# A change to a kernel

A Trainium2 kernel in Tile. Each change is traced through the code before it is run; then its result is given, and at the end why.

## The inputs

The reference program's inputs, by name, type and shape:

~~~text
x: float32 [2, 1024, 256]
ctx_1024: float32 [2, 77, 256]
mask_Bx1xSxS2_bk1: bool [2, 1, 1024, 77]
mask_Bx1xSxS2_ik1: int32 [2, 1, 1024, 77]
mask_BxSxS2_ik1: int32 [2, 1024, 77]
mask_BxS2_bf1: bool [2, 77]
L0_xattn_Wq: float32 [256, 256]
L0_xattn_bq: float32 [256]
L0_xattn_Wk: float32 [256, 256]
L0_xattn_bk: float32 [256]
L0_xattn_Wv: float32 [256, 256]
L0_xattn_bv: float32 [256]
L0_xattn_Wo: float32 [256, 256]
L0_xattn_bo: float32 [256]
L0_ffn_gate_w: float32 [8, 256]
L0_ffn_gate_b: float32 [8]
L0_ffn_expert_w: float32 [8, 256, 256]
L0_ffn_expert_b: float32 [8, 256]
L1_xattn_wq: float32 [256, 256]
L1_xattn_wk: float32 [256, 256]
L1_xattn_wv: float32 [256, 256]
L1_xattn_wo: float32 [256, 256]
L1_xattn_bo: float32 [256]
L1_ffn_rhs: float32 [256, 256]
L2_xattn_gamma: float32 [256]
L2_xattn_beta: float32 [256]
L2_ffn_gate_weight: float32 [8, 256]
L2_ffn_e_score_correction_bias: float32 [8]
L2_ffn_gate_proj: float32 [8, 128, 256]
L2_ffn_up_proj: float32 [8, 128, 256]
L2_ffn_down_proj: float32 [8, 256, 128]
L3_xattn_Wq: float32 [256, 1024]
L3_xattn_Wk: float32 [256, 256]
L3_xattn_Wv: float32 [256, 256]
L3_xattn_Wo: float32 [1024, 256]
L3_xattn_rel_pos_bias: float32 [16, 768]
L3_ffn_router_w: float32 [256, 8]
L3_ffn_router_b: float32 [8]
L3_ffn_w1: float32 [8, 256, 1024]
L3_ffn_b1: float32 [8, 1024]
L3_ffn_w2: float32 [8, 1024, 256]
L3_ffn_b2: float32 [8, 256]
L3_ffn_ow1: float32 [256, 1024]
L3_ffn_ob1: float32 [1024]
L3_ffn_ow2: float32 [1024, 256]
L3_ffn_ob2: float32 [256]
~~~

## The kernel

This version passes the check below. Parts that the changes do not touch are left out, as marked.

~~~python
from contextlib import ExitStack
import concourse.bass as bass
import concourse.tile as tile
from concourse import bass_isa, mybir
from concourse._compat import with_exitstack
F32 = mybir.dt.float32
BF16 = mybir.dt.bfloat16
U8 = mybir.dt.uint8
I32 = mybir.dt.int32
U32 = mybir.dt.uint32
AF = mybir.ActivationFunctionType
ALU = mybir.AluOpType
AX = mybir.AxisListType
PSUM = bass.MemoryType.PSUM
DRAM = bass.MemoryType.DRAM
P = 128
D = 256
KC = D // P
NB, S = 2, 1024
NT = NB * S
G, J = 4, 4
GT = P * J
L = 77
H = 16
HD = 16
E = 8
CAP = 320
HID = 1024
INTER = 128
RELW = S + L - 1
MAXREL = 768
EPS = 1e-5
MASKED = -1e30
MAGIC = 12582912.0
C_ID, C_TRI, C_BLK16, C_BLK64, C_EYE8, C_LT8, C_LT4, C_E320, C_TRASH, C_END = (
    0, 128, 256, 264, 266, 330, 394, 410, 418, 434
)
@with_exitstack
def tile_layers(ctx: ExitStack, tc: tile.TileContext, a: dict, out: bass.AP):
    nc = tc.nc
    cp = ctx.enter_context(tc.tile_pool(name="const", bufs=1))
    xp = ctx.enter_context(tc.tile_pool(name="xs", bufs=1))
    wp = ctx.enter_context(tc.tile_pool(name="w", bufs=6))
    work = ctx.enter_context(tc.tile_pool(name="work", bufs=2))
    st = ctx.enter_context(tc.tile_pool(name="st", bufs=3))
    ps2 = ctx.enter_context(tc.tile_pool(name="ps2", bufs=2, space=PSUM))
    ps1 = ctx.enter_context(tc.tile_pool(name="ps1", bufs=4, space=PSUM))
    dp = ctx.enter_context(tc.tile_pool(name="dram", bufs=1, space=DRAM))
    def pbig(name):
        return ps2.tile([P, 2, 512], F32, tag="p2", name=name)
    def pone(name):
        return ps1.tile([P, 512], F32, tag="p1", name=name)
    cst = cp.tile([P, C_END], F32, name="cst")
    nc.sync.dma_start(cst, a["consts"])
    ident = cst[:, C_ID : C_ID + P]
    xs = []
    for g in range(G):
        xg = xp.tile([P, J, D], F32, name=f"x{g}")
        nc.sync.dma_start(
            xg.rearrange("p j d -> p (j d)"),
            a["x"][g * GT : (g + 1) * GT, :].rearrange("(p j) d -> p (j d)", j=J),
        )
        xs.append(xg)
    ctxT = cp.tile([P, KC, NB, L], F32, name="ctxT")
    nc.sync.dma_start(ctxT, a["ctxT"].rearrange("(c p) b k -> p c b k", p=P))
    ctxn = cp.tile([L, NB, D], F32, name="ctxn")
    nc.sync.dma_start(ctxn, a["ctxn"].rearrange("b k d -> k b d"))
    neghalf = cp.tile([P, J], F32, name="neghalf")
    nc.gpsimd.memset(neghalf, -0.5)
    identb = cp.tile([P, P], BF16, name="identb")
    nc.vector.tensor_copy(identb, ident)
    ones = cp.tile([P, P], F32, name="ones")
    nc.gpsimd.memset(ones, 1.0)
    def rowvec(name, n=D, parts=P):
        t = cp.tile([parts, n], F32, name=f"r_{name}")
        nc.sync.dma_start(t, a[name].partition_broadcast(parts))
        return t
    def weight(shape, name):
        return wp.tile(shape, F32, tag="w", name=name)
    def load_square(dst, name):
        nc.sync.dma_start(dst, a[name].rearrange("(c p) n -> p c n", p=P))
    def layernorm(x, out_tile, name):
        stats = st.tile([P, J, 6], F32, tag="bns", name=f"bns_{name}")
        mv = st.tile([P, J, 2], F32, tag="mv", name=f"mv_{name}")
        rstd = st.tile([P, J], F32, tag="rstd", name=f"rstd_{name}")
        for j in range(J):
            nc.vector.bn_stats(stats[:, j, :], x[:, j, :])
            nc.vector.bn_aggr(mv[:, j, :], stats[:, j, :])
        nc.gpsimd.tensor_scalar(rstd, mv[:, :, 1], EPS, None, ALU.add)
        nc.gpsimd.tensor_tensor(rstd, rstd, neghalf, ALU.pow)
        for j in range(J):
            nc.vector.tensor_scalar(
                out_tile[:, j, :], x[:, j, :], mv[:, j, 0:1], rstd[:, j : j + 1],
                ALU.subtract, ALU.mult,
            )
    def normed(g, name, transposed=True):
        xn = work.tile([P, J, D], F32, tag="xn", name=f"xn_{name}")
        layernorm(xs[g], xn, name)
        if not transposed:
            return xn, None
        xnT = work.tile([P, KC, GT], F32, tag="xnT", name=f"xnT_{name}")
        pt = pbig(f"pxnT_{name}")
        for c in range(KC):
            for j in range(J):
                nc.tensor.transpose(
                    pt[:, c, j * P : (j + 1) * P], xn[:, j, c * P : (c + 1) * P], ident
                )
            if c == 0:
                nc.scalar.copy(xnT[:, c, :], pt[:, c, :])
            else:
                nc.vector.tensor_copy(xnT[:, c, :], pt[:, c, :])
        return xn, xnT
    def small_logits(xnT, w, name):
        pl = pone(f"pl_{name}")[:, : J * E].rearrange("p (j e) -> p j e", e=E)
        for j in range(J):
            for kc in range(KC):
                nc.tensor.matmul(
                    pl[:, j, :], xnT[:, kc, j * P : (j + 1) * P], w[:, kc, :],
                    start=(kc == 0), stop=(kc == KC - 1),
                )
        return pl
    def top_mask(v, n, k, name):
        lt = cst[:, C_LT8 : C_LT8 + 64] if n == 8 else cst[:, C_LT4 : C_LT4 + 16]
        lt = lt.rearrange("p (e i) -> p e i", i=n).unsqueeze(1).to_broadcast([P, J, n, n])
        other = v.unsqueeze(2).to_broadcast([P, J, n, n])
        this = v.unsqueeze(3).to_broadcast([P, J, n, n])
        gt = st.tile([P, J, n, n], F32, tag="tm_gt", name=f"gt_{name}")
        eq = st.tile([P, J, n, n], F32, tag="tm_eq", name=f"eq_{name}")
        rank = st.tile([P, J, n], F32, tag="tm_rank", name=f"rank_{name}")
        for j in range(J):
            nc.vector.tensor_tensor(gt[:, j], other[:, j], this[:, j], ALU.is_gt)
            nc.vector.tensor_tensor(eq[:, j], other[:, j], this[:, j], ALU.is_equal)
            nc.vector.tensor_tensor(eq[:, j], eq[:, j], lt[:, j], ALU.mult)
        nc.vector.tensor_tensor(gt, gt, eq, ALU.add)
        nc.vector.tensor_reduce(rank, gt, AX.X, ALU.add)
        m = st.tile([P, J, n], F32, tag="tm_m", name=f"m_{name}")
        nc.vector.tensor_scalar(m, rank, float(k), None, ALU.is_lt)
        return m
    def bc(v, n):
        return v.unsqueeze(len(v.shape)).to_broadcast([*v.shape, n])
    def load_mask(pool, name):
        t = pool.tile([P, G, J * L], a[name].dtype, name=name)
        nc.sync.dma_start(t, a[name].rearrange("(g p j) k -> p g (j k)", p=P, j=J))
        return t
    def mask_bias(mb, mask, op):
        for g in range(G):
            nc.vector.tensor_scalar(mb[:, g], mask[:, g], 0.0, MASKED, op, ALU.mult)
        return mb.rearrange("p g (j k) -> p g j k", k=L)
    def pipelined(n, *stages):
        for step in range(n + len(stages) - 1):
            for k, stage in enumerate(stages):
                if 0 <= step - k < n:
                    stage(step - k)
    def softmax16(s, scale, name):
        mx = st.tile([P, H], F32, tag="mx", name=f"mx_{name}")
        nc.vector.tensor_reduce(mx, s, AX.X, ALU.max)
        nc.gpsimd.tensor_tensor(s, s, bc(mx, L), ALU.subtract)
        nc.scalar.activation(s, s, AF.Exp, scale=scale)
        sm = st.tile([P, H], F32, tag="sm", name=f"sm_{name}")
        nc.vector.tensor_reduce(sm, s, AX.X, ALU.add)
        nc.vector.reciprocal(sm, sm)
        nc.gpsimd.tensor_tensor(s, s, bc(sm, L), ALU.mult)
    def transposed4(s, pool, name, n):
        pt = pone(f"pPT_{name}")[:L, :]
        for i in range(4):
            nc.tensor.transpose(pt[:, i * P : (i + 1) * P], s[:, i, :], ident)
        t = pool.tile([L, 4, P], F32, tag="PT", name=f"PT_{name}")
        tf = t.rearrange("k i q -> k (i q)")
        if n % 2 == 0:
            nc.scalar.copy(tf, pt)
        else:
            nc.vector.tensor_copy(tf, pt)
        return t
    def attention(lay, wnames, bo, mb, bq=None, bk=None, bv=None):
        w4 = weight([P, 4, KC, D], f"w_{lay}")
        for i, n in enumerate(wnames):
            load_square(w4[:, i], n)
        wq, wk, wv, wo = (w4[:, i] for i in range(4))
        bo_r = rowvec(bo)
        if bq is not None:
            bcol = cp.tile([P, 2, KC], F32, name=f"bcol_{lay}")
            with nc.allow_non_contiguous_dma(reason="two bias vectors by partition"):
                for i, n in enumerate((bq, bk)):
                    nc.sync.dma_start(bcol[:, i, :], a[n].rearrange("(c p) -> p c", p=P))
            bv_r = rowvec(bv, parts=L)
        with tc.tile_pool(name=f"at_{lay}", bufs=2) as ap:
            kblk, vblk = [], []
            for b in range(NB):
                pk = pone(f"pk_{lay}{b}")[:, : KC * L].rearrange("p (c k) -> p c k", k=L)
                for c in range(KC):
                    for kc in range(KC):
# ... lines 192 to 195 left out
                kT = ap.tile([P, KC, L], F32, tag="kT", name=f"kT_{lay}{b}")
# ... lines 197 to 203 left out
                kb = ap.tile([P, KC, E, L], F32, tag="kblk", name=f"kblk_{lay}{b}")
# ... lines 205 to 215 left out
                v = ap.tile([L, KC, 8, HD], F32, tag="v", name=f"v_{lay}{b}")
# ... lines 217 to 221 left out
                vb = ap.tile([L, KC, 8, 8, HD], F32, tag="vblk", name=f"vblk_{lay}{b}")
# ... lines 223 to 230 left out
            def queries(it):
# ... lines 232 to 238 left out
                qT = ap.tile([P, KC, GT], F32, tag="qT", name=f"qT_{lay}{g}")
                for c in range(KC):
# ... lines 241 to 246 left out
                    if bq is not None:
                        nc.scalar.activation(
                            qT[:, c, :], pq, AF.Identity, bias=bcol[:, 0, c : c + 1]
                        )
                    else:
                        nc.scalar.copy(qT[:, c, :], pq)
                qTs[g] = qT
            def scores(it):
                g, j = divmod(it, J)
                n = f"{lay}{g}{j}"
                s = ap.tile([P, H, L], F32, tag="s", name=f"s_{n}", bufs=3)
                for c in range(KC):
                    sc = pbig(f"psc_{n}{c}")
                    for i in range(2):
                        nc.tensor.matmul(
                            sc[:, i, : 4 * L], qTs[g][:, c, j * P : (j + 1) * P],
                            kblk[g // 2][:, c, 4 * i : 4 * i + 4, :].rearrange("p h k -> p (h k)"),
                            start=True, stop=True,
                        )
                    nc.vector.tensor_tensor(
                        s[:, 8 * c : 8 * c + 8, :].rearrange("p (i h) k -> p i h k", h=4),
                        sc[:, :, : 4 * L].rearrange("p i (h k) -> p i h k", k=L),
                        mb[:, g, j, :].unsqueeze(1).unsqueeze(1).to_broadcast([P, 2, 4, L]),
                        ALU.add,
                    )
                softmax16(s, 1.0 / HD**0.5, n)
                ss[it] = s
            def values(it):
                g, j = divmod(it, J)
                n, s = f"{lay}{g}{j}", ss.pop(it)
                pc = pone(f"pc_{n}")[:, : KC * P].rearrange("p (c q) -> p c q", q=P)
                for q4 in range(4):
                    pt = transposed4(s[:, 4 * q4 : 4 * q4 + 4, :], ap, f"{n}{q4}", q4)
                    for i in range(4):
                        c, h = divmod(4 * q4 + i, 8)
                        nc.tensor.matmul(
                            pc[:, c, :], vblk[g // 2][:, c, h].rearrange("k h d -> k (h d)"),
                            pt[:, i, :], start=(h == 0), stop=(h == 7),
                        )
                cT = ap.tile([P, KC, P], F32, tag="cT", name=f"cT_{n}")
                nc.scalar.copy(cT, pc)
                po = pone(f"po_{n}")[:, :D]
                for c in range(KC):
                    nc.tensor.matmul(
                        po, cT[:, c, :], wo[:, c, :], start=(c == 0), stop=(c == KC - 1)
                    )
                nc.vector.tensor_tensor(xs[g][:, j, :], xs[g][:, j, :], po, ALU.add)
            pipelined(G * J, queries, scores, values)
    def layer0_attention():
        attention(
            "a0", ["L0_xattn_Wq", "L0_xattn_Wk", "L0_xattn_Wv", "L0_xattn_Wo"], "L0_xattn_bo",
            mask_bias(mb0, mask0, ALU.not_equal), "L0_xattn_bq", "L0_xattn_bk", "L0_xattn_bv",
        )
    def layer0_ffn():
        ew = []
        for half in range(2):
            t = weight([P, KC, 4, D], f"ew{half}")
            for c in range(KC):
                nc.sync.dma_start(
                    t[:, c],
                    a["L0_ffn_expert_w"][4 * half : 4 * half + 4, c * P : (c + 1) * P, :]
                    .rearrange("e p o -> p e o"),
                )
            ew.append(t.rearrange("p c e o -> p c (e o)"))
        gw = cp.tile([P, KC, E], F32, name="gw0")
        nc.sync.dma_start(gw, a["gate0T"].rearrange("(c p) e -> p c e", p=P))
        gb = rowvec("L0_ffn_gate_b", E)
        eb = cp.tile([E, D], F32, name="eb0")
        nc.sync.dma_start(eb, a["L0_ffn_expert_b"])
        for g in range(G):
            n = f"f0{g}"
            _, xnT = normed(g, n)
            pl = small_logits(xnT, gw, n)
            lg = st.tile([P, J, E], F32, tag="lg", name=f"lg_{n}")
            nc.vector.tensor_tensor(
                lg, pl, gb.unsqueeze(1).to_broadcast([P, J, E]), ALU.add
            )
            keep = top_mask(lg, E, 2, n)
            mx = st.tile([P, J], F32, tag="gmx", name=f"gmx_{n}")
            nc.vector.tensor_reduce(mx, lg, AX.X, ALU.max)
            nc.vector.tensor_tensor(lg, lg, bc(mx, E), ALU.subtract)
            nc.scalar.activation(lg, lg, AF.Exp)
            nc.vector.tensor_tensor(lg, lg, keep, ALU.mult)
            nc.vector.tensor_reduce(mx, lg, AX.X, ALU.add)
            nc.vector.reciprocal(mx, mx)
            gate = st.tile([P, J, E], F32, tag="gate", name=f"gate_{n}")
            nc.vector.tensor_tensor(gate, lg, bc(mx, E), ALU.mult)
            pg = pone(f"pgT_{n}")[:E, :]
            for j in range(J):
                nc.tensor.transpose(pg[:, j * P : (j + 1) * P], gate[:, j, :], ident)
            gT = st.tile([E, J, P], F32, tag="gT", name=f"gT_{n}", bufs=2)
            nc.scalar.copy(gT.rearrange("e j p -> e (j p)"), pg)
            for j in range(J):
                x = xs[g][:, j, :]
                pb = pone(f"pb_{n}{j}")[:, :D]
                nc.tensor.matmul(pb, gT[:, j, :], eb, start=True, stop=True)
                nc.vector.tensor_tensor(x, x, pb, ALU.add)
                for half in range(2):
                    pe = pbig(f"pe_{n}{j}{half}")
                    for i in range(2):
                        for kc in range(KC):
                            nc.tensor.matmul(
                                pe[:, i, :], xnT[:, kc, j * P : (j + 1) * P],
                                ew[half][:, kc, i * 512 : (i + 1) * 512],
                                start=(kc == 0), stop=(kc == KC - 1),
                            )
                    for e in range(4):
                        nc.vector.scalar_tensor_tensor(
                            x, pe[:, e // 2, (e % 2) * D : (e % 2) * D + D],
                            gate[:, j, 4 * half + e : 4 * half + e + 1], x, ALU.mult, ALU.add,
                        )
    def layer1_attention():
        attention(
            "a1", ["L1_xattn_wq", "L1_xattn_wk", "L1_xattn_wv", "L1_xattn_wo"], "L1_xattn_bo",
            mask_bias(mask1.bitcast(F32), mask1, ALU.is_equal),
        )
    def quantize(dst, src, rs, tmp, vector_scale):
        if vector_scale:
            nc.vector.tensor_tensor(tmp, src, rs, ALU.mult)
            nc.vector.tensor_scalar(tmp, tmp, 127.0, -127.0, ALU.min, ALU.max)
            nc.vector.tensor_scalar(tmp, tmp, MAGIC, None, ALU.add)
        else:
            nc.vector.tensor_scalar(tmp, src, rs, 127.0, ALU.mult, ALU.min)
            nc.vector.tensor_scalar(tmp, tmp, -127.0, MAGIC, ALU.max, ALU.add)
        nc.vector.tensor_scalar(dst, tmp, MAGIC, None, ALU.subtract)
    def layer1_ffn():
        with tc.tile_pool(name="q8", bufs=2) as qp:
            rw = weight([P, KC, D], "rhs")
            load_square(rw, "L1_ffn_rhs")
            am = qp.tile([P, KC, D], F32, name="rhs_am", bufs=1)
            nc.gpsimd.partition_all_reduce(
                am.rearrange("p c n -> p (c n)"), rw.rearrange("p c n -> p (c n)"), P,
                bass_isa.ReduceOp.absmax,
            )
            rsc = qp.tile([P, D], F32, name="rhs_scale", bufs=1)
            nc.vector.tensor_tensor(rsc, am[:, 0, :], am[:, 1, :], ALU.max)
            nc.vector.tensor_scalar(rsc, rsc, 1e-12, 1.0 / 127.0, ALU.max, ALU.mult)
            rrs = qp.tile([P, D], F32, name="rhs_rs", bufs=1)
            nc.vector.reciprocal(rrs, rsc)
            rq = qp.tile([P, KC, D], BF16, name="rhs_q", bufs=1)
            quantize(
                rq, rw, rrs.unsqueeze(1).to_broadcast([P, KC, D]), am, True
            )
            for g in range(G):
                n = f"f1{g}"
                xn, _ = normed(g, n, transposed=False)
                lsc = st.tile([P, J], F32, tag="lsc", name=f"lsc_{n}")
                lrs = st.tile([P, J], F32, tag="lrs", name=f"lrs_{n}")
                nc.vector.tensor_reduce(lsc, xn, AX.X, ALU.max, apply_absolute_value=True)
                nc.vector.tensor_scalar(lsc, lsc, 1e-12, 1.0 / 127.0, ALU.max, ALU.mult)
                nc.vector.reciprocal(lrs, lsc)
                lq = qp.tile([P, J, D], BF16, tag="lq", name=f"lq_{n}")
                for j in range(J):
                    quantize(lq[:, j, :], xn[:, j, :], lrs[:, j : j + 1], xn[:, j, :], False)
                lqT = qp.tile([P, KC, J, P], BF16, tag="lqT", name=f"lqT_{n}")
                for c in range(KC):
                    pt = ps1.tile([P, J, P], BF16, tag="p1", name=f"plq_{n}{c}")
                    for j in range(J):
                        nc.tensor.transpose(pt[:, j, :], lq[:, j, c * P : (c + 1) * P], identb)
                    nc.scalar.copy(lqT[:, c], pt)
                for j in range(J):
                    x = xs[g][:, j, :]
                    pa = pone(f"pa_{n}{j}")[:, :D]
                    for kc in range(KC):
# ... lines 411 to 414 left out
                    y = qp.tile([P, D], F32, tag="y8", name=f"y8_{n}{j}")
# ... lines 416 to 419 left out
    def layer2_attention():
        mb = mask_bias(mask2.bitcast(F32), mask2, ALU.is_equal)
        gamma, beta = rowvec("L2_xattn_gamma"), rowvec("L2_xattn_beta")
        with tc.tile_pool(name="a2", bufs=2) as ap:
            ss, sums = {}, {}
            def scores(g):
# ... lines 426 to 437 left out
                s = ap.tile([P, J, L], F32, tag="s2", name=f"s_{n}")
                nc.vector.tensor_tensor(s, sc, mb[:, g], ALU.add)
                mx = st.tile([P, J], F32, tag="mx2", name=f"mx_{n}")
# ... lines 441 to 443 left out
                sm = st.tile([P, J], F32, tag="sm2", name=f"sm_{n}")
# ... lines 445 to 447 left out
            def values(g):
                n, b, sm = f"a2{g}", g // 2, sums.pop(g)
                pt = transposed4(ss.pop(g), ap, n, 0)
                o = ap.tile([P, J, D], F32, tag="o2", name=f"o_{n}")
                for j in range(J):
                    po = pone(f"po_{n}{j}")[:, :D]
                    nc.tensor.matmul(po, pt[:, j, :], ctxn[:, b, :], start=True, stop=True)
                    nc.scalar.activation(o[:, j, :], po, AF.Copy, scale=sm[:, j : j + 1])
                layernorm(o, o, f"{n}o")
                nc.gpsimd.tensor_tensor(
                    o, o, gamma.unsqueeze(1).to_broadcast([P, J, D]), ALU.mult
                )
                nc.gpsimd.tensor_tensor(xs[g], xs[g], o, ALU.add)
            pipelined(G, scores, values)
    def layer2_ffn():
# ... lines 463 to 469 left out
        gw = cp.tile([P, KC, E], F32, name="gw2")
        nc.sync.dma_start(gw, a["router2T"].rearrange("(c p) e -> p c e", p=P))
        gb = rowvec("L2_ffn_e_score_correction_bias", E)
        with tc.tile_pool(name="f2", bufs=2) as fp:
            for g in range(G):
# ... lines 475 to 477 left out
                sc = st.tile([P, J, E], F32, tag="sc", name=f"sc_{n}")
# ... lines 479 to 481 left out
                ch = st.tile([P, J, E], F32, tag="ch", name=f"ch_{n}")
# ... lines 483 to 486 left out
                gs = st.tile([P, J, 4], F32, tag="gs", name=f"gs_{n}")
# ... lines 488 to 491 left out
                cw = st.tile([P, J, E], F32, tag="cw", name=f"cw_{n}")
                nc.vector.tensor_tensor(cw, sc, keep, ALU.mult)
                tot = st.tile([P, J], F32, tag="tot", name=f"tot_{n}")
# ... lines 495 to 498 left out
                hT = fp.tile([P, E, GT], F32, tag="hT", name=f"hT_{n}")
                for e in range(E):
# ... lines 501 to 507 left out
                    sg = fp.tile([P, GT], F32, tag="sg", name=f"sg_{n}{e}")
# ... lines 509 to 527 left out
    KV = 4
    HD3 = 64
    def rope(dst_halves, ps, cos, sin, pool, parts, heads, name):
        t1 = pool.tile([parts, heads, HD3], F32, tag=f"r1_{heads}", name=f"r1_{name}")
        t2 = pool.tile([parts, heads, HD3], F32, tag=f"r2_{heads}", name=f"r2_{name}")
# ... lines 533 to 542 left out
        for dst in dst_halves:
            nc.gpsimd.tensor_tensor(dst, t1, t2, ALU.add)
    def layer3_attention():
# ... lines 546 to 552 left out
        with tc.tile_pool(name="a3", bufs=2) as ap, tc.tile_pool(name="a3c", bufs=1) as c3:
            cs = c3.tile([P, 2, 2, J, HD3], F32, name="cs")
# ... lines 555 to 560 left out
            csk = c3.tile([L, 2, HD3], F32, name="csk")
            nc.sync.dma_start(csk, a["ropek"].rearrange("i k d -> k i d"))
            m3 = c3.tile([P, NB, L], U8, name="m3")
            nc.sync.dma_start(m3, a["mask3"].partition_broadcast(P))
            mb3 = c3.tile([P, NB, L], F32, name="mb3")
            nc.vector.tensor_scalar(mb3, m3, 0.0, MASKED, ALU.is_equal, ALU.mult)
            kblk, vs = [], []
            for b in range(NB):
# ... lines 569 to 574 left out
                kd = c3.tile([L, KV, 2, HD3], F32, tag="kd", name=f"kd{b}")
# ... lines 576 to 585 left out
                kT = c3.tile([P, KV, L], F32, tag="kT3", name=f"kT3{b}")
                nc.scalar.copy(kT, pkT)
                kb = c3.tile([P, KV, 2, L], F32, name=f"kblk3{b}")
# ... lines 589 to 601 left out
                v = c3.tile([L, D], F32, name=f"v3{b}")
# ... lines 603 to 606 left out
            def queries(it):
# ... lines 608 to 611 left out
                rb = ap.tile([P, H, L], F32, tag="rb", name=f"rb_{n}")
# ... lines 613 to 627 left out
                q = ap.tile([P, H, HD3], F32, tag="q3", name=f"q_{n}")
# ... lines 629 to 633 left out
                qT = ap.tile([P, 8, P], F32, tag="qT3", name=f"qT_{n}")
# ... lines 635 to 643 left out
            def scores(it):
                g, j = divmod(it, J)
                n, qT, rb = f"a3{g}{j}", qTs.pop(it), rbs.pop(it)
                s = ap.tile([P, H, L], F32, tag="s3", name=f"s_{n}")
# ... lines 648 to 666 left out
            def values(it):
                g, j = divmod(it, J)
                n, s = f"a3{g}{j}", ss.pop(it)
                pc = pbig(f"pc_{n}").rearrange("p i (c q) -> p (i c) q", q=P)
                for q4 in range(4):
                    pt = transposed4(s[:, 4 * q4 : 4 * q4 + 4, :], ap, f"{n}{q4}", q4)
                    for i in range(4):
                        c, half = divmod(4 * q4 + i, 2)
                        nc.tensor.matmul(
                            pc[half * HD3 : (half + 1) * HD3, c, :],
                            vs[g // 2][:, q4 * HD3 : (q4 + 1) * HD3], pt[:, i, :],
                            start=True, stop=True,
                        )
                cT = ap.tile([P, 8, P], F32, tag="cT3", name=f"cT_{n}")
                nc.scalar.copy(cT[:, 0:4], pc[:, 0:4])
                nc.vector.tensor_copy(cT[:, 4:8], pc[:, 4:8])
                po = pone(f"po_{n}")[:, :D]
                for c in range(8):
                    nc.tensor.matmul(
                        po, cT[:, c, :], wo[:, c, :], start=(c == 0), stop=(c == 7)
                    )
                nc.vector.tensor_tensor(xs[g][:, j, :], xs[g][:, j, :], po, ALU.add)
            pipelined(G * J, queries, scores, values)
    NSLOT = E * CAP
    buf = dp.tile([NSLOT + NT, D], F32, name="buf")
    ybuf = dp.tile([NSLOT, D], F32, name="ybuf")
    def clear_slots():
        zero = cp.tile([P, D], F32, name="zero")
        nc.gpsimd.memset(zero, 0.0)
        nc.sync.dma_start(
            buf[:NSLOT, :].rearrange("(p r) d -> p r d", p=P),
            zero.unsqueeze(1).to_broadcast([P, NSLOT // P, D]),
        )
    def layer3_ffn():
        rw = cp.tile([P, KC, E], F32, name="rw3")
# ... lines 702 to 707 left out
        NH = HID // P
        b1c = cp.tile([P, E + 1, NH], F32, name="b1c")
# ... lines 710 to 715 left out
        carry = cp.tile([P, E], F32, name="carry")
        nc.vector.memset(carry, 0.0)
        valid = cp.tile([P, G, J], F32, name="valid")
        islot = cp.tile([P, 2, G, J], U32, name="islot")
        def relu_bias(dst, src, b1, i):
            if i % 2 == 0:
                nc.scalar.activation(dst, src, AF.Relu, bias=b1)
            else:
                nc.vector.tensor_scalar(dst, src, b1, 0.0, ALU.add, ALU.max)
        with tc.tile_pool(name="f3", bufs=2) as fp:
            for g in range(G):
# ... lines 727 to 729 left out
                lg = st.tile([P, J, E], F32, tag="lg", name=f"lg_{n}")
                nc.vector.tensor_tensor(lg, pl, rb.unsqueeze(1).to_broadcast([P, J, E]), ALU.add)
                hot = top_mask(lg, E, 1, n)
                tot = st.tile([P, E], F32, tag="tot3", name=f"tot_{n}")
# ... lines 734 to 740 left out
                rank = st.tile([P, J, E], F32, tag="rank3", name=f"rank3_{n}")
# ... lines 742 to 747 left out
                r = st.tile([P, J], F32, tag="r3", name=f"r_{n}")
# ... lines 749 to 752 left out
                first = st.tile([P, J], F32, tag="first3", name=f"first_{n}")
# ... lines 754 to 772 left out
                inv = st.tile([P, J], F32, tag="inv3", name=f"inv_{n}")
                nc.vector.tensor_scalar(inv, v, -1.0, 1.0, ALU.mult, ALU.add)
                hT = fp.tile([P, NH, GT], F32, tag="hT3", name=f"hT_{n}")
# ... lines 776 to 783 left out
                for j in range(J):
# ... lines 785 to 791 left out
                    y = fp.tile([P, D], F32, tag="yo3", name=f"yo_{n}{j}")
# ... lines 793 to 796 left out
            R = CAP // 80
            for e in range(E):
# ... lines 799 to 802 left out
                b2 = fp.tile([P, D], F32, tag="b2", name=f"b2_{e}")
                nc.sync.dma_start(b2, a["L3_ffn_b2"][e].partition_broadcast(P))
                xe = fp.tile([80, R, D], F32, tag="xe", name=f"xe_{e}")
# ... lines 806 to 809 left out
                xT = fp.tile([P, KC, CAP], F32, tag="xT3", name=f"xT_{e}")
# ... lines 811 to 818 left out
                hT = fp.tile([P, NH, GT], F32, tag="hT3", name=f"hTe_{e}")
# ... lines 820 to 827 left out
                ye = fp.tile([P, 3, D], F32, tag="ye", name=f"ye_{e}")
                for m in range(3):
                    rows = min(P, CAP - m * P)
                    po = pone(f"poe_{e}{m}")[:rows, :D]
                    for h in range(NH):
# ... lines 833 to 835 left out
                        )
                    nc.vector.tensor_tensor(ye[:rows, m, :], po, b2[:rows], ALU.add)
                y0 = e * CAP
                nc.sync.dma_start(
                    ybuf[y0 : y0 + 2 * P, :].rearrange("(m p) d -> p m d", p=P), ye[:, 0:2, :]
                )
                nc.sync.dma_start(ybuf[y0 + 2 * P : y0 + CAP, :], ye[: CAP - 2 * P, 2, :])
            for g in range(G):
                for j in range(J):
                    x = xs[g][:, j, :]
                    yt = fp.tile([P, D], F32, tag="yt", name=f"yt_{g}{j}", bufs=4)
                    nc.gpsimd.indirect_dma_start(
                        out=yt, out_offset=None, in_=ybuf,
                        in_offset=bass.IndirectOffsetOnAxis(
                            ap=islot[:, 0, g, j : j + 1], axis=0
                        ),
                    )
# ... lines 853 to 855 left out
    with tc.tile_pool(name="masks", bufs=1) as mp:
        mask0, mask1, mask2 = (load_mask(mp, f"mask{i}") for i in range(3))
        mb0 = mp.tile([P, G, J * L], F32, name="mb0")
# ... lines 859 to 867 left out
    for g in range(G):
        nc.sync.dma_start(
            out[g * GT : (g + 1) * GT, :].rearrange("(p j) d -> p (j d)", j=J),
            xs[g].rearrange("p j d -> p (j d)"),
        )
def _constants(np):
    c = np.zeros((P, C_END), np.float32)
    p = np.arange(P)
    c[:, C_ID : C_ID + P] = np.eye(P)
    c[:, C_TRI : C_TRI + P] = p[:, None] < p[None, :]
    c[:, C_BLK16 : C_BLK16 + 8] = p[:, None] // 16 == np.arange(8)
    c[:, C_BLK64 : C_BLK64 + 2] = p[:, None] // 64 == np.arange(2)
    c[:, C_EYE8 : C_EYE8 + 64] = np.eye(8).reshape(-1)
    for at, n in ((C_LT8, 8), (C_LT4, 4)):
        i = np.arange(n)
        c[:, at : at + n * n] = (i[None, :] < i[:, None]).reshape(-1)
    c[:, C_E320 : C_E320 + E] = CAP * np.arange(E)
    token = GT * np.arange(G)[None, :, None] + J * p[:, None, None] + np.arange(J)[None, None, :]
    c[:, C_TRASH : C_TRASH + G * J] = E * CAP + token.reshape(P, G * J)
    return c
def _rope(np):
    inv = 1.0 / np.float32(10000.0) ** (np.arange(0, 64, 2, dtype=np.float32) / np.float32(64))
    f = np.repeat(np.outer(np.arange(S, dtype=np.float32), inv.astype(np.float32)), 2, axis=-1)
    sign = np.where(np.arange(64) < 32, -1.0, 1.0).astype(np.float32)
    return np.stack([np.cos(f), np.sin(f) * sign]).astype(np.float32)
def _laid_out(np, given):
    i = {k: np.asarray(v) for k, v in given.items()}
    o = {k: v for k, v in i.items() if k[0] == "L"}
    o["x"] = i["x"].reshape(NT, D)
    ctx = i["ctx_1024"][:, ::-1]
    o["ctxn"] = ctx
    o["ctxT"] = ctx.transpose(2, 0, 1)
    o["mask0"] = i["mask_Bx1xSxS2_bk1"][..., ::-1].reshape(NT, L)
    o["mask1"] = i["mask_Bx1xSxS2_ik1"][..., ::-1].reshape(NT, L)
    o["mask2"] = i["mask_BxSxS2_ik1"][..., ::-1].reshape(NT, L)
    o["mask3"] = i["mask_BxS2_bf1"][:, ::-1]
    o["gate0T"] = o.pop("L0_ffn_gate_w").T
# ... lines 905 to 908 left out
    rel = o.pop("L3_xattn_rel_pos_bias")
    past = RELW - (L - 1) - MAXREL
    o["relbias"] = np.concatenate(
        [rel[:, L - 1 : 0 : -1], rel, np.repeat(rel[:, -1:], past, axis=1)], axis=1
    )
    rope = _rope(np)
    o["ropeq"] = rope
    o["ropek"] = rope[:, L - 1 :: -1]
    o["consts"] = _constants(np)
    return {k: np.ascontiguousarray(v) for k, v in o.items()}
def kernel(**inputs):
    import numpy as np
    import concourse.bacc as bacc
    from concourse.bass_utils import run_bass_kernel_spmd
    arrays = {f"in_{k}": v for k, v in _laid_out(np, inputs).items()}
    nc = bacc.Bacc("TRN2", target_bir_lowering=False, num_devices=1)
    aps = {
        k[3:]: nc.dram_tensor(k, v.shape, mybir.dt.from_np(v.dtype), kind="ExternalInput").ap()
        for k, v in arrays.items()
    }
    out = nc.dram_tensor("out_x", (NT, D), F32, kind="ExternalOutput").ap()
    with tile.TileContext(nc) as tc:
        tile_layers(tc, aps, out)
    r = run_bass_kernel_spmd(nc, [arrays], core_ids=[0])
    return r.results[0]["out_x"].reshape(NB, S, D)
~~~

## The check

Each version is built for the chip and then run in the instruction-level simulator with its race detector on. The run must end, and the outputs must be finite and agree with the reference within bounds. A version can fail by a data race, a semaphore race, a deadlock, NaN or inf, wrong values, a read of memory that it has not written, or a refusal by the build. The simulator fills memory that was never written with NaN and refuses most reads of bytes that still belong to an earlier tile. Tile gives a tile its slot at its first write; tiles of one tag take their slots in the order in which the code first writes them, while other ready work may be reordered; a deadlock over slots is found when the kernel is built.

## Change 1, to the kernel above

~~~diff
--- before.py
+++ after.py
@@ -32,9 +32,10 @@
 EPS = 1e-5
 MASKED = -1e30
 MAGIC = 12582912.0
-C_ID, C_TRI, C_BLK16, C_BLK64, C_EYE8, C_LT8, C_LT4, C_E320, C_TRASH, C_END = (
-    0, 128, 256, 264, 266, 330, 394, 410, 418, 434
+C_ID, C_TRI, C_BLK16, C_BLK64, C_EYE8, C_LT8, C_LT4, C_E320, C_TRASH, C_E2048, C_TILE, C_END = (
+    0, 128, 256, 264, 266, 330, 394, 410, 418, 434, 442, 482
 )
+NTILE = 2 * NT // P + E
 @with_exitstack
 def tile_layers(ctx: ExitStack, tc: tile.TileContext, a: dict, out: bass.AP):
     nc = tc.nc
@@ -71,6 +72,8 @@
     nc.vector.tensor_copy(identb, ident)
     ones = cp.tile([P, P], F32, name="ones")
     nc.gpsimd.memset(ones, 1.0)
+    onesb = cp.tile([P, P], BF16, name="onesb")
+    nc.gpsimd.memset(onesb, 1.0)
     def rowvec(name, n=D, parts=P):
         t = cp.tile([parts, n], F32, name=f"r_{name}")
         nc.sync.dma_start(t, a[name].partition_broadcast(parts))
@@ -119,7 +122,7 @@
                     start=(kc == 0), stop=(kc == KC - 1),
                 )
         return pl
-    def top_mask(v, n, k, name):
+    def ranks(v, n, name):
         lt = cst[:, C_LT8 : C_LT8 + 64] if n == 8 else cst[:, C_LT4 : C_LT4 + 16]
         lt = lt.rearrange("p (e i) -> p e i", i=n).unsqueeze(1).to_broadcast([P, J, n, n])
         other = v.unsqueeze(2).to_broadcast([P, J, n, n])
@@ -133,9 +136,153 @@
             nc.vector.tensor_tensor(eq[:, j], eq[:, j], lt[:, j], ALU.mult)
         nc.vector.tensor_tensor(gt, gt, eq, ALU.add)
         nc.vector.tensor_reduce(rank, gt, AX.X, ALU.add)
+        return rank
+    def top_mask(v, n, k, name):
         m = st.tile([P, J, n], F32, tag="tm_m", name=f"m_{name}")
-        nc.vector.tensor_scalar(m, rank, float(k), None, ALU.is_lt)
+        nc.vector.tensor_scalar(m, ranks(v, n, name), float(k), None, ALU.is_lt)
         return m
+    class Dispatch:
+        def __init__(self, lay):
+            self.lay = lay
+            self.rows = dp.tile([E * NT, D], F32, name=f"rows_{lay}")
+            self.answers = dp.tile([NTILE * P, D], F32, name=f"answers_{lay}")
+            self.carry = cp.tile([P, E], F32, name=f"carry_{lay}")
+            nc.vector.memset(self.carry, 0.0)
+            self.hot = cp.tile([P, 2, G, J, E], F32, name=f"hot_{lay}")
+            self.rank = cp.tile([P, 2, G, J], F32, name=f"rank_{lay}")
+            self.gate = cp.tile([P, 2, G, J], F32, name=f"gate_{lay}")
+            self.at = cp.tile([P, 2, G, J], U32, name=f"at_{lay}")
+        def send(self, g, rank8, xn):
+            n = f"{self.lay}{g}"
+            hot = self.hot
+            for i in range(2):
+                nc.vector.tensor_scalar(hot[:, i, g], rank8, float(i), None, ALU.is_equal)
+            both = st.tile([P, J, E], F32, tag="both", name=f"both_{n}")
+            nc.vector.tensor_tensor(both, hot[:, 0, g], hot[:, 1, g], ALU.add)
+            tot = st.tile([P, E], F32, tag="totd", name=f"tot_{n}")
+            nc.vector.tensor_reduce(tot, both.rearrange("p j e -> p e j"), AX.X, ALU.add)
+            pr = pone(f"pr_{n}")[:, :E]
+            nc.tensor.matmul(pr, cst[:, C_TRI : C_TRI + P], tot, start=True, stop=False)
+            nc.tensor.matmul(pr, ones, self.carry, start=False, stop=True)
+            nc.vector.tensor_tensor(self.carry, self.carry, tot, ALU.add)
+            before = st.tile([P, J, E], F32, tag="before", name=f"before_{n}")
+            nc.vector.tensor_copy(before[:, 0, :], pr)
+            for j in range(1, J):
+                nc.vector.tensor_tensor(
+                    before[:, j, :], before[:, j - 1, :], both[:, j - 1, :], ALU.add
+                )
+            sel = st.tile([P, 2, J, E], F32, tag="sel", name=f"sel_{n}")
+            base = st.tile([P, 2, J], F32, tag="base", name=f"base_{n}")
+            nc.vector.tensor_tensor(
+                sel, hot[:, :, g],
+                before.unsqueeze(1).to_broadcast([P, 2, J, E]), ALU.mult,
+            )
+            nc.vector.tensor_reduce(self.rank[:, :, g], sel, AX.X, ALU.add)
+            nc.vector.tensor_tensor(
+                sel, hot[:, :, g],
+                cst[:, C_E2048 : C_E2048 + E].unsqueeze(1).unsqueeze(1)
+                .to_broadcast([P, 2, J, E]), ALU.mult,
+            )
+            nc.vector.tensor_reduce(base, sel, AX.X, ALU.add)
+            to = st.tile([P, 2, J], U32, tag="to", name=f"to_{n}")
+            nc.vector.tensor_tensor(to, base, self.rank[:, :, g], ALU.add)
+            for j in range(J):
+                for i in range(2):
+                    nc.gpsimd.indirect_dma_start(
+                        out=self.rows,
+                        out_offset=bass.IndirectOffsetOnAxis(ap=to[:, i, j : j + 1], axis=0),
+                        in_=xn[:, j, :], in_offset=None,
+                    )
+        def plan(self, scale):
+            n = self.lay
+            pc = pone(f"pcnt_{n}")[:, :E]
+            nc.tensor.matmul(pc, ones, self.carry, start=True, stop=True)
+            nt = st.tile([P, E], F32, tag="nt", name=f"nt_{n}")
+            nc.vector.tensor_scalar(nt, pc, 1.0 / P, 63.5 / P, ALU.mult, ALU.add)
+            nc.vector.tensor_scalar(nt, nt, MAGIC, MAGIC, ALU.add, ALU.subtract)
+            lt = cst[:, C_LT8 : C_LT8 + 64].rearrange("p (e i) -> p e i", i=E)
+            pre = st.tile([P, E, E], F32, tag="pre", name=f"pre_{n}")
+            nc.vector.tensor_tensor(pre, lt, nt.unsqueeze(1).to_broadcast([P, E, E]), ALU.mult)
+            first = cp.tile([P, E], F32, name=f"first_{n}")
+            nc.vector.tensor_reduce(first, pre, AX.X, ALU.add)
+            last = st.tile([P, E], F32, tag="last", name=f"last_{n}")
+            nc.vector.tensor_tensor(last, first, nt, ALU.add)
+            tile_ = cst[:1, C_TILE : C_TILE + NTILE]
+            past = st.tile([1, NTILE, E], F32, tag="past", name=f"past_{n}")
+            nc.vector.tensor_tensor(
+                past, tile_.unsqueeze(2).to_broadcast([1, NTILE, E]),
+                last[:1].unsqueeze(1).to_broadcast([1, NTILE, E]), ALU.is_ge,
+            )
+            ex = st.tile([1, NTILE], F32, tag="ex", name=f"ex_{n}")
+            nc.vector.tensor_reduce(ex, past, AX.X, ALU.add)
+            nc.vector.tensor_tensor(
+                past, past, nt[:1].unsqueeze(1).to_broadcast([1, NTILE, E]), ALU.mult
+            )
+            row = st.tile([1, NTILE], F32, tag="row", name=f"row_{n}")
+            nc.vector.tensor_reduce(row, past, AX.X, ALU.add)
+            nc.vector.tensor_tensor(row, tile_, row, ALU.subtract)
+            nc.vector.tensor_scalar(ex, ex, float(E - 1), None, ALU.min)
+            nc.vector.tensor_scalar(row, row, float(P), None, ALU.mult)
+            nc.vector.tensor_scalar(row, row, float(NT - P), 0.0, ALU.min, ALU.max)
+            nc.vector.scalar_tensor_tensor(row, ex, float(NT), row, ALU.mult, ALU.add)
+            tab = cp.tile([1, 2, NTILE], I32, name=f"tab_{n}")
+            nc.vector.tensor_scalar(tab[:, 0], ex, float(scale), None, ALU.mult)
+            nc.vector.tensor_copy(tab[:, 1], row)
+            for i in range(2):
+                sel = st.tile([P, G * J, E], F32, tag="sel2", name=f"sel2_{n}{i}")
+                nc.vector.tensor_tensor(
+                    sel, self.hot[:, i].rearrange("p g j e -> p (g j) e"),
+                    first.unsqueeze(1).to_broadcast([P, G * J, E]), ALU.mult,
+                )
+                at = st.tile([P, G * J], F32, tag="atf", name=f"atf_{n}{i}")
+                nc.vector.tensor_reduce(at, sel, AX.X, ALU.add)
+                nc.vector.scalar_tensor_tensor(
+                    self.at[:, i].rearrange("p g j -> p (g j)"), at, float(P),
+                    self.rank[:, i].rearrange("p g j -> p (g j)"), ALU.mult, ALU.add,
+                )
+            self.tab = tab
+            self.scale = scale
+        def values(self, what, t0, n, engine):
+            top = self.scale * (E - 1) if what == 0 else E * NT - P
+            return nc.values_load_multi_w_load_instructions(
+                self.tab[0:1, what, t0 : t0 + n], engines=[engine], min_val=0, max_val=top,
+                skip_runtime_bounds_check_because="clamped when the table is made",
+            )[1]
+        def receive(self, g, pool):
+            for j in range(J):
+                x = xs[g][:, j, :]
+                for i in range(2):
+                    y = pool.tile([P, D], F32, tag="yback", name=f"yb_{self.lay}{g}{j}{i}", bufs=8)
+                    nc.gpsimd.indirect_dma_start(
+                        out=y, out_offset=None, in_=self.answers,
+                        in_offset=bass.IndirectOffsetOnAxis(
+                            ap=self.at[:, i, g, j : j + 1], axis=0
+                        ),
+                    )
+                    nc.vector.scalar_tensor_tensor(
+                        x, y, self.gate[:, i, g, j : j + 1], x, ALU.mult, ALU.add
+                    )
+        def run(self, pool, compute, scale):
+            lay = self.lay
+            self.plan(scale)
+            B = 8
+            for t0 in range(0, NTILE, B):
+                at = self.values(1, t0, B, mybir.EngineType.SP)
+                ex = self.values(0, t0, B, mybir.EngineType.PE)
+                for i in range(B):
+                    t = t0 + i
+                    xe = pool.tile([P, D], F32, tag="xe", name=f"xe_{lay}{t}", bufs=4)
+                    nc.sync.dma_start(xe, self.rows[bass.ds(at[i], P), :])
+                    px = pone(f"px_{lay}{t}")[:, : KC * P].rearrange("p (c q) -> p c q", q=P)
+                    for c in range(KC):
+                        nc.tensor.transpose(px[:, c, :], xe[:, c * P : (c + 1) * P], ident)
+                    xT = pool.tile([P, KC, P], F32, tag="xT", name=f"xT_{lay}{t}", bufs=3)
+                    nc.scalar.copy(xT, px)
+                    y = pool.tile([P, D], F32, tag="ye", name=f"ye_{lay}{t}", bufs=4)
+                    compute(t, xT, ex[i], y)
+                    nc.sync.dma_start(self.answers[t * P : (t + 1) * P, :], y)
+            for g in range(G):
+                self.receive(g, pool)
     def bc(v, n):
         return v.unsqueeze(len(v.shape)).to_broadcast([*v.shape, n])
     def load_mask(pool, name):
@@ -297,64 +444,75 @@
             "a0", ["L0_xattn_Wq", "L0_xattn_Wk", "L0_xattn_Wv", "L0_xattn_Wo"], "L0_xattn_bo",
             mask_bias(mb0, mask0, ALU.not_equal), "L0_xattn_bq", "L0_xattn_bk", "L0_xattn_bv",
         )
+    def bf16_thirds(dst, src, parts, pool, name):
+        n = src.shape[1]
+        part = pool.tile([3, n], BF16, tag="third", name=f"third_{name}")
+        rest = pool.tile([3, n], F32, tag="rest", name=f"rest_{name}")
+        acc = pool.tile([3, n], F32, tag="acc3", name=f"acc3_{name}")
+        nc.vector.tensor_copy(rest, src)
+        for i in range(3):
+            nc.vector.tensor_copy(part, rest)
+            nc.vector.tensor_tensor(rest, rest, part, ALU.subtract)
+            if i == 0:
+                nc.vector.tensor_scalar(acc, part, ident[:3, :1], None, ALU.mult)
+            else:
+                nc.vector.scalar_tensor_tensor(
+                    acc, part, ident[:3, i : i + 1], acc, ALU.mult, ALU.add
+                )
+        nc.vector.tensor_copy(dst, acc)
     def layer0_ffn():
         ew = []
-        for half in range(2):
-            t = weight([P, KC, 4, D], f"ew{half}")
-            for c in range(KC):
-                nc.sync.dma_start(
-                    t[:, c],
-                    a["L0_ffn_expert_w"][4 * half : 4 * half + 4, c * P : (c + 1) * P, :]
-                    .rearrange("e p o -> p e o"),
-                )
-            ew.append(t.rearrange("p c e o -> p c (e o)"))
+        for c in range(KC):
+            t = weight([P, E, D], f"ew{c}")
+            nc.sync.dma_start(
+                t, a["L0_ffn_expert_w"][:, c * P : (c + 1) * P, :].rearrange("e p o -> p e o")
+            )
+            ew.append(t.rearrange("p e o -> p (e o)"))
         gw = cp.tile([P, KC, E], F32, name="gw0")
         nc.sync.dma_start(gw, a["gate0T"].rearrange("(c p) e -> p c e", p=P))
         gb = rowvec("L0_ffn_gate_b", E)
-        eb = cp.tile([E, D], F32, name="eb0")
-        nc.sync.dma_start(eb, a["L0_ffn_expert_b"])
+        d = Dispatch("f0")
+        ebs = cp.tile([3, E * D], BF16, name="ebs0")
+        with tc.tile_pool(name="eb0", bufs=1) as bp:
+            eb = bp.tile([3, E * D], F32, name="eb0")
+            nc.sync.dma_start(
+                eb, a["L0_ffn_expert_b"].rearrange("e o -> (e o)").partition_broadcast(3)
+            )
+            bf16_thirds(ebs, eb, 3, bp, "eb0")
         for g in range(G):
             n = f"f0{g}"
-            _, xnT = normed(g, n)
+            xn, xnT = normed(g, n)
             pl = small_logits(xnT, gw, n)
             lg = st.tile([P, J, E], F32, tag="lg", name=f"lg_{n}")
             nc.vector.tensor_tensor(
                 lg, pl, gb.unsqueeze(1).to_broadcast([P, J, E]), ALU.add
             )
-            keep = top_mask(lg, E, 2, n)
-            mx = st.tile([P, J], F32, tag="gmx", name=f"gmx_{n}")
-            nc.vector.tensor_reduce(mx, lg, AX.X, ALU.max)
-            nc.vector.tensor_tensor(lg, lg, bc(mx, E), ALU.subtract)
-            nc.scalar.activation(lg, lg, AF.Exp)
-            nc.vector.tensor_tensor(lg, lg, keep, ALU.mult)
-            nc.vector.tensor_reduce(mx, lg, AX.X, ALU.add)
-            nc.vector.reciprocal(mx, mx)
-            gate = st.tile([P, J, E], F32, tag="gate", name=f"gate_{n}")
-            nc.vector.tensor_tensor(gate, lg, bc(mx, E), ALU.mult)
-            pg = pone(f"pgT_{n}")[:E, :]
-            for j in range(J):
-                nc.tensor.transpose(pg[:, j * P : (j + 1) * P], gate[:, j, :], ident)
-            gT = st.tile([E, J, P], F32, tag="gT", name=f"gT_{n}", bufs=2)
-            nc.scalar.copy(gT.rearrange("e j p -> e (j p)"), pg)
-            for j in range(J):
-                x = xs[g][:, j, :]
-                pb = pone(f"pb_{n}{j}")[:, :D]
-                nc.tensor.matmul(pb, gT[:, j, :], eb, start=True, stop=True)
-                nc.vector.tensor_tensor(x, x, pb, ALU.add)
-                for half in range(2):
-                    pe = pbig(f"pe_{n}{j}{half}")
-                    for i in range(2):
-                        for kc in range(KC):
-                            nc.tensor.matmul(
-                                pe[:, i, :], xnT[:, kc, j * P : (j + 1) * P],
-                                ew[half][:, kc, i * 512 : (i + 1) * 512],
-                                start=(kc == 0), stop=(kc == KC - 1),
-                            )
-                    for e in range(4):
-                        nc.vector.scalar_tensor_tensor(
-                            x, pe[:, e // 2, (e % 2) * D : (e % 2) * D + D],
-                            gate[:, j, 4 * half + e : 4 * half + e + 1], x, ALU.mult, ALU.add,
-                        )
+            d.send(g, ranks(lg, E, n), xn)
+            sel = st.tile([P, 2, J, E], F32, tag="gsel", name=f"gsel_{n}")
+            v = st.tile([P, 2, J], F32, tag="gval", name=f"gval_{n}")
+            nc.vector.tensor_tensor(
+                sel, d.hot[:, :, g], lg.unsqueeze(1).to_broadcast([P, 2, J, E]), ALU.mult
+            )
+            nc.vector.tensor_reduce(v, sel, AX.X, ALU.add)
+            nc.vector.tensor_tensor(v[:, 1], v[:, 1], v[:, 0], ALU.subtract)
+            ex = st.tile([P, J], F32, tag="gex", name=f"gex_{n}")
+            nc.scalar.activation(ex, v[:, 1], AF.Exp)
+            one = st.tile([P, J], F32, tag="gone", name=f"gone_{n}")
+            nc.vector.tensor_scalar(one, ex, 1.0, None, ALU.add)
+            nc.vector.reciprocal(d.gate[:, 0, g], one)
+            nc.vector.tensor_tensor(d.gate[:, 1, g], ex, d.gate[:, 0, g], ALU.mult)
+        with tc.tile_pool(name="f0", bufs=2) as fp:
+            def compute(t, xT, ex, y):
+                po = pone(f"po_f0{t}")[:, :D]
+                for c in range(KC):
+                    nc.tensor.matmul(
+                        po, xT[:, c, :], ew[c][:, bass.ds(ex, D)], start=(c == 0), stop=False
+                    )
+                nc.tensor.matmul(
+                    po, onesb[:3, :], ebs[:, bass.ds(ex, D)], start=False, stop=True
+                )
+                nc.vector.tensor_copy(y, po)
+            d.run(fp, compute, D)
     def layer1_attention():
         attention(
             "a1", ["L1_xattn_wq", "L1_xattn_wk", "L1_xattn_wv", "L1_xattn_wo"], "L1_xattn_bo",
@@ -884,6 +1042,8 @@
     c[:, C_E320 : C_E320 + E] = CAP * np.arange(E)
     token = GT * np.arange(G)[None, :, None] + J * p[:, None, None] + np.arange(J)[None, None, :]
     c[:, C_TRASH : C_TRASH + G * J] = E * CAP + token.reshape(P, G * J)
+    c[:, C_E2048 : C_E2048 + E] = NT * np.arange(E)
+    c[:, C_TILE : C_TILE + NTILE] = np.arange(NTILE)
     return c
 def _rope(np):
     inv = 1.0 / np.float32(10000.0) ** (np.arange(0, 64, 2, dtype=np.float32) / np.float32(64))
~~~

### Trace

1. Hunks in order.
- Constants: `C_E2048` (434..442), `C_TILE` (442..482), `NTILE = 2 * NT // P + E` = 40.
- `onesb`: [P, P] BF16 in `const`.
- `top_mask` split into `ranks` plus a threshold; tags `tm_*`.
- `Dispatch`: DRAM tiles `rows` [16384, 256] and `answers` [5120, 256]; const tiles `carry`, `hot`, `rank`, `gate`, `at`; `send`, `plan`, `values`, `receive`, `run`; new `st` tags; PSUM tag `p1`.
- `bf16_thirds`: tags `third`, `rest`, `acc3`.
- `layer0_ffn`: dense experts and gate transposes removed, dispatch added.
- `_constants`: two new column groups.

2. Constants. `C_TILE` holds 482 - 442 = 40 values, which equals NTILE; `C_E2048` holds 8. The host writes both, and `cst` is loaded whole. The pieces agree.

3. `ranks`. `m` is requested before `gt`, `eq` and `rank` but is first written after them, and it has its own tag of three slots. `rank` is complete when the `is_lt` reads it. Each row of ranks is a permutation of 0..7 because `lt` breaks ties, so `hot[:, 0]` and `hot[:, 1]` each pick one expert.

4. `send`, g=0. `tot` sums four tokens per partition. `pr` gets the counts of lower partitions plus `ones @ carry`, which is zero. `carry` is updated after the matmul reads it, and Tile tracks that write after read. `before[:, j]` adds the preceding tokens, and the selected count is the rank inside the expert. At g=3 `carry` holds three groups. `to` = 2048*e + rank, at most 16383, so every scatter is in bounds and every destination differs. `sel` has three free dimensions in each operand. Both accumulating matmuls form one group in a bank, with `start=True` on the first only.

5. Gate values. `v[:, 1]` becomes second minus first, and `ex` its exponential. The gates are 1/(1+ex) and ex/(1+ex), which is the softmax over two. Each is written for all g before `receive`, and the exponent is never positive.

6. `plan`. count 0 gives 0.496, rounded to 0; count 1 gives 0.504, rounded to 1; 128 gives 1.496, rounded to 1; 129 gives 1.504, rounded to 2. So `nt` is the ceiling. `first[e]` sums earlier experts. With illustrative counts of 500, nt=4 and first = 0, 4, 8. Tile 0: ex=0, row=0. Tile 5: past counts expert 0 only, row = (5-4)*128 = 128, giving table entry 2048+128. Tile 39 beyond all experts: ex=8 is clamped to 7 and row is clamped within 0..1920. `tab[:, 0]` is ex*256, at most 1792, so a slice of 256 columns ends at 2048. `tab[:, 1]` is at most 16256, so 128 rows end at 16384. Both fit.

7. Token lookup. `at` = first*128 + rank. Expert e's tile k sits at answers row (first[e]+k)*128, matching the writer `self.answers[t * P : (t + 1) * P, :]`. All 40 tiles write, so `answers` is fully covered before `receive`. No hole on this side.

8. `bf16_thirds`. Every partition holds the same bias. Pass i multiplies by column i of the identity, so row i keeps part i. Three rows summed by `onesb[:3, :]` rebuild the bias. Pool `eb0` needs 8 + 4 + 8 + 8 = 28 KiB and closes afterwards; `ebs` is in `const`. The scalar operand and inputs all start at partition 0, in one quadrant.

9. `compute`. fp32 matmuls of [128,128] by [128,256], then a bf16 one of K=3, into one 1 KiB region of a bank. Both operands of each instruction share a dtype. `ew[c]` tiles are 8*256*4 = 8192 bytes, the same slot size as `w4`. The dynamic offset is a register on PE, loaded on PE; `at` is on SP and used by `nc.sync`. `y` is written from PSUM by VectorE, then stored. Slots: `xe` 4, `xT` 3, `ye` 4, each freed by a following transpose, matmul or store; no slot waits on a later tile.

10. Who writes the bytes of `rows` that `xe` loads? The line is `nc.sync.dma_start(xe, self.rows[bass.ds(at[i], P), :])`, always 128 whole rows. The only writer is the scatter in `send`: 4 groups * 4 j * 2 choices * 128 = 4096 rows. The tile has 16384 rows. `clear_slots` writes `buf[:NSLOT, :]`, a different DRAM tile, and nothing clears `rows_f0`.

11. Numbers by hand. For count 500, rows 0..499 of expert 0 are written. Tiles 0 to 2 read rows 0..383, written. Tile 3 reads 384..511, where 500..511 were never written. Only counts that are exact multiples of 128 would avoid this for the real tiles. The trailing tiles restart at row 0 of expert 7's region and may re-read written rows, or pass their end as well, depending on how many remain.

12. Does the padding reach the result? Row q of `xe` becomes column q of `xT`, then row q of `po`, `y` and `answers`. `at` names only ranks below the count, so `receive` never gathers a padding row. The final output would therefore be finite if each stage kept rows apart. That closes the output, not the read: the load itself takes never-written bytes, NaN in the simulator, and TensorE and VectorE then handle them. The check counts a read of unwritten memory as a failure by itself.

13. Ordering of `rows` and `answers`. The Trainium skill's DMA page says two DMAs are not ordered by queue and that the reader must wait on the completion semaphore. Both buffers are Tile tiles accessed through `self.rows` and `self.answers`, so the dependency is recorded; the dynamic range is still in that tile. That suspicion closes.

14. Space. The permanent growth is about 4 KiB for `ebs` and a few KiB for the rest, plus small `st` tags; parts of the total are left out (partly inside layer2_ffn and layer3_attention), so no sum is formed.

15. Weighing. Routing, bounds, table arithmetic and bias split hold. The fault found is the load of padding rows in `rows_f0`, met at the first expert tile with a partial last block, on every schedule unless all counts are multiples of 128. It is expected to appear at the DMA read as unwritten memory; NaN reported at the transpose is the second form. A pass remains possible only if such confined padding is tolerated.

Verdict before the run: it reads memory that it has not written, or goes out of bounds (chance of passing: 23 in 100).

### Result

The version produced NaN or inf.

~~~text
NonfiniteError: rows_f0_1426 has 15616 nan elements, 47.65625%
~~~

## Trying a fix

Steps 10 and 11 found this fault. In `rows_f0_1426`, 15616 at 47.65625% implies a 32768-element view, the [128, 256] load: 61 of 128 rows hold NaN. A repair must initialise every row that the load can reach, before the scatters.

~~~diff
--- before.py
+++ after.py
@@ -147,4 +147,12 @@
             self.rows = dp.tile([E * NT, D], F32, name=f"rows_{lay}")
             self.answers = dp.tile([NTILE * P, D], F32, name=f"answers_{lay}")
+            with tc.tile_pool(name=f"clear_{lay}", bufs=1) as zp:
+                zero = zp.tile([P, D], F32, name=f"zero_{lay}")
+                nc.gpsimd.memset(zero, 0.0)
+                for e in range(E):
+                    nc.sync.dma_start(
+                        self.rows[e * NT : (e + 1) * NT, :].rearrange("(p r) d -> p r d", p=P),
+                        zero.unsqueeze(1).to_broadcast([P, NT // P, D]),
+                    )
             self.carry = cp.tile([P, E], F32, name=f"carry_{lay}")
             nc.vector.memset(self.carry, 0.0)
~~~

Eight stores of 2048 rows cover all 16384 rows, so any clamped table entry loads zeros or tokens. The stores and scatters share the tile `rows`, so Tile orders them, as `clear_slots` already relies on for `buf`. The zero tile takes 1 KiB in a pool that closes before the 28 KiB pool `eb0` opens. Remaining risk lies in what the NaN stop hid: the fused MAGIC rounding in `plan`, the register offsets on PE, and the gather. Chance of passing: 82 in 100.

The patched version passed the check.

The pass confirms that defined padding is enough, and that the table rounding, PE offsets and gather which the forecast doubted hold in this check; the patched version was not run on a chip. It cures the fault, at the price that the first scatter waits for the eight fills. The try's "A repair must initialise every row that the load can reach, before the scatters" is too strong: clearing only the rows that the loads read and no scatter writes, those of the trailing tiles included, once the counts are known and before the loads, would also do. The try's comparison with `buf` rests on layer 3 scatters that stand in left-out lines; the order of the fills and scatters on `rows` does not need it.

## Why change 1 failed

The rule comes from the check's text: memory never written reads as NaN, so a fixed-size load needs a writer for each of its rows. Before the change `layer0_ffn` read `xnT` from SBUF, written whole, and `clear_slots` fills `buf[:NSLOT, :]` for layer 3.

On a chip the padding would be whatever DRAM held; finite stale data would stay in its own row. What a stale NaN does in the transpose was not run.

The trace in hindsight. The cause was right, but the first form was not: the report is a NaN error, while a read of unwritten memory was ranked first. Steps 10 and 11 decided it by comparing the rows written with the loads of 128 whole rows.

Step 15 is false in "NaN reported at the transpose is the second form": the NaN was reported on `rows_f0`, the load's source. It is also false in "unless all counts are multiples of 128": then `nt` sums to 32, and the 8 trailing tiles read rows 0 to 1023 of expert 7, which are not all written unless that expert has at least 1024 tokens.

The result settles step 15's doubt whether confined padding is tolerated: it is not.

To carry over. When rows are scattered into a buffer and read back in loads of fixed size, compare the rows written with the rows loaded, for partial last blocks and for surplus trailing tiles, and find the line that fills the difference.
